# Transformer stages over 1024 tokens: routed expert feed-forward and two attentions

A Trainium2 kernel in raw Bass, and a series of changes to it. Each change is traced through the code, then its result is given.

The kernel keeps `x` in SBUF as two blocks of 512 tokens and runs the six entries of `STAGES` over it, the feed-forward stages with eight routed experts and the attention stages `attn0` and `attn1`. Each engine has its own program, and only semaphores order the engines. In `attn1` a block has 32 heads and eight groups of four: the tensor engine writes scores to bank `hd % 3`, the vector engine adds the bias and takes the minimum, and the scalar engine writes exponentials to a slot of `pb` and raises `exp_s`. `probs_turn` transposes that slot into bank 3, 4 or 6 and raises `t_ps`, and the scalar or vector engine copies the bank into `pbt`, raising `pta_s` or `ptd_s`. `pv(g)` multiplies a group into one half of bank 5 and raises `pv_ps`, and `out_t(g)` copies that half out and raises `ot_s`.

## The inputs

The reference program's inputs, by name, type and shape:

~~~text
L0_attn_Z_in: float32 [4, 256, 256]
L0_attn_A_l: float32 [32, 32]
L0_attn_r_l: float32 [1]
L0_attn_B_l: float32 [32, 32]
L0_attn_C_l: float32 [32, 32]
L0_ffn_rn_pre1: float32 [256]
L0_ffn_rn_pre2: float32 [256]
L0_ffn_rn_post1: float32 [256]
L0_ffn_rn_post2: float32 [256]
L0_ffn_rn_post: float32 [256]
L0_ffn_w_gate: float32 [256, 1024]
L0_ffn_w_up: float32 [256, 1024]
L0_ffn_w_down: float32 [1024, 256]
L0_ffn_router_w: float32 [256, 8]
L0_ffn_router_scale: float32 [256]
L0_ffn_per_expert_scale: float32 [8]
L0_ffn_we_gate: float32 [8, 256, 128]
L0_ffn_we_up: float32 [8, 256, 128]
L0_ffn_we_down: float32 [8, 128, 256]
L1_attn_w_dkv: float32 [128, 256]
L1_attn_w_q: float32 [256, 256]
L1_attn_w_uk: float32 [256, 128]
L1_attn_w_uv: float32 [256, 128]
L1_attn_w_o: float32 [256, 256]
L1_ffn_wg: float32 [256, 8]
L1_ffn_w1: float32 [8, 128, 256]
L1_ffn_w2: float32 [8, 256, 128]
~~~

## The kernel

This version passes the check below. Parts that the changes do not touch are left out, as marked.

~~~python
from collections import namedtuple
from contextlib import ExitStack
import concourse.bass as bass
from concourse import mybir
F32 = mybir.dt.float32
F32R = mybir.dt.float32r
U32 = mybir.dt.uint32
ALU = mybir.AluOpType
ACT = mybir.ActivationFunctionType
AX = mybir.AxisListType
P = 128
D = 256
TOKENS = 1024
TILES = TOKENS // P
BT = 4
BLK = BT * P
KC = D // P
E = 8
J0 = 8
U0 = J0 + E
U1 = E
LN_EPS = 1e-5
RMS_EPS = 1e-6
ROOT = float(D) ** -0.5
SA = 32
HEADS = 16
HD = D // HEADS
SLOT = 32
SEQ = 256
LAG = 2
STAGES = ["ffn0", "attn0", "ffn0", "ffn1", "attn1", "ffn1"]
WA = 2 * D + 2 * P + D + D + 2 * D
W_Q, W_C, W_K, W_V, W_O = 0, 2 * D, 3 * D, 4 * D, 5 * D
ROWS = 3 * HD
STEP = 64
Stage = namedtuple("Stage", "s kind p k before after d0 d1")
FAR = 3.0e38
NA = 3
N_SETUP = 6
def program(nc, x_in, w0, w1, wr, pre, posts, att0, r0, ident_in, cap_in, iota_in, wa, sel_in, bias_in, out,
            stages=STAGES):
    with ExitStack() as ctx:
        def sb(name, shape, dt=F32):
            return ctx.enter_context(nc.sbuf_tensor(name, shape, dt))
        def sem(name):
            return ctx.enter_context(nc.semaphore(name))
        ps = ctx.enter_context(nc.psum_tensor("ps", [P, 8, 512], F32))
# ... lines 48 to 53 left out
        NST = 2
# ... lines 55 to 100 left out
        pt = sb("pt", [SA, SA])
        macc1 = gel[:, :, :].rearrange("p s (t d) -> p (s t) d", d=D)
        mt = gel[:, :, :].rearrange("p s (c d) -> p s c d", c=2)
        att = act32[:, :, :].rearrange("p s (c d) -> p s c d", c=2)
        with ExitStack() as first:
            def sb0(name, shape, dt=F32R):
                return first.enter_context(nc.sbuf_tensor(name, shape, dt))
            w0u_h = sb0("w0u_h", [P, U0, KC, 2, P])
            w0u_l = sb0("w0u_l", [P, U0, KC, 2, P])
            w0d_h = sb0("w0d_h", [P, U0, D])
            w0d_l = sb0("w0d_l", [P, U0, D])
        wa_h = sb("wa_h", [P, WA], F32R)
        wa_l = sb("wa_l", [P, WA], F32R)
        sel = sb("sel", [P, 4, 4, P], F32R)
        bias = sb("bias", [P, 3 * P])
        ch = sb("ch", [P, BLK], F32R)
        cl = sb("cl", [P, BLK], F32R)
        qh = sb("qh", [P, 2, BLK], F32R)
        ql = sb("ql", [P, 2, BLK], F32R)
        kh, kl = ah, al
        qs = sb("qs", [P, HEADS // 2, BLK], F32R)
        ks = sb("ks", [P, HEADS // 2, BLK], F32R)
        va = sb("va", [P, BT, HEADS, SLOT])
        pb = sb("pb", [P, 3, 3 * P])
        pbt = sb("pbt", [P, 2, 4, 3 * P])
        wa_raw = va[:, :, :, :].rearrange("p t h s -> p (t h s)")[:, 0:WA]
        sel_raw = pbt[:, :, :, :].rearrange("p g j q -> p (g j q)")[:, 0:16 * P]
        ot = [b[:, :, :].rearrange("p s (g q) -> p (s g) q", q=SEQ) for b in (gel, act32)]
        on = comb[:, 0:2, :]
        oth = sb("oth", [P, 2, KC, P], F32R)
        otl = sb("otl", [P, 2, KC, P], F32R)
        mark = sb("mark", [P, 1])
        nmin = sb("nmin", [P, 4, 2])
        rec = sb("rec", [P, 2, HEADS])
        x_in_s = [sem(f"x_loaded{b}") for b in range(2)]
        ident_s = sem("ident_loaded")
        pre_s = sem("pre_weights_loaded")
        const_s = sem("consts_loaded")
        stage_s = [sem(f"stage_loaded{i}") for i in range(NST)]
# ... lines 140 to 157 left out
        down_s = sem("down_ready")
        acc_s = sem("moe_accumulated")
        h1_s = sem("hidden1_ready")
        ah1_s = sem("hidden1_hi_ready")
# ... lines 162 to 213 left out
        exp_s = sem("probs_ready")
        t_ps = sem("probs_t_in_psum")
        ptd_s = sem("probs_t_by_dve")
        pta_s = sem("probs_t_by_act")
        pv_ps = sem("pv_in_psum")
        ot_s = sem("out_t_ready")
        ob_ps = sem("out_back_in_psum")
        rec_s = sem("softmax_reciprocal")
# ... lines 222 to 229 left out
        for s, kind in enumerate(stages):
# ... lines 231 to 233 left out
            blocks[kind] += 2
        f0, norms = blocks["ffn0"], 2 * len(stages)
        routed = {}
        for st in plan:
            if st.kind.startswith("ffn"):
                for b in range(2):
                    routed[st.kind, st.k + b] = len(routed)
        def zt_count(p):
            return sum(1 for st in plan if st.kind != "attn0" for b in range(2) if st.p + b <= p)
        def units(st, b, kind):
            return {"ffn0": U0, "ffn1": U1}[kind] * ({"ffn0": st.d0, "ffn1": st.d1}[kind] + b * (st.kind == kind))
        def before(st, b):
            return st.kind if b else st.before
        blocks_before_attn1 = [st.d1 for st in plan if st.kind == "attn1"][0] if "attn1" in stages else 0
        def prepare_at(st, b):
            return 5 if b == 0 else 4
        last_ffn0 = max(st.s for st in plan if st.kind == "ffn0")
        WL = 4
        TK = 11
        by_act = (1, 3)
        def copied(hd):
            mine = [j for j in range(4) if (j in by_act) == (hd % 4 in by_act)]
            return pta_s if hd % 4 in by_act else ptd_s, len(mine) * (hd // 4) + mine.index(hd % 4) + 1
        def turn_bank(hd):
            return (3, 4, 6)[hd % 3]
        def out_bank(n, t):
            return 5 if t and n % 2 else 7
        @block.sync
        def _(sp):
            def load_x(b):
                sp.dma_start(x[:, BT * b:BT * (b + 1), :],
                             x_in[BLK * b:BLK * (b + 1), :].rearrange("(t p) d -> p t d", p=P)).then_inc(x_in_s[b], 16)
            load_x(0)
            for u in range(U0 + U1):
                if u >= NST:
                    sp.wait_ge(w_lo, u - NST + 1)
# ... lines 270 to 273 left out
            if "attn1" in stages:
                for b in range(2):
                    sp.wait_ge(x_s[b], last_ffn0 + 1)
                sp.dma_start(wa_raw, wa).then_inc(wa_s, 16)
                sp.dma_start(sel_raw, sel_in.rearrange("p a b c -> p (a b c)")).then_inc(sel_in_s, 16)
                sp.dma_start(bias[:, :], bias_in).then_inc(sel_in_s, 16)
            for b in range(2):
                sp.wait_ge(x_s[b], len(stages))
                sp.dma_start(out[BLK * b:BLK * (b + 1), :].rearrange("(t p) d -> p t d", p=P),
                             x[:, BT * b:BT * (b + 1), :]).then_inc(out_s, 16)
            sp.wait_ge(out_s, 32)
        @block.gpsimd
        def _(pool):
# ... lines 287 to 291 left out
            def ln_scale(p):
# ... lines 293 to 295 left out
                if kind == "ffn0":
                    mul, add = 1.0 + RMS_EPS, RMS_EPS * LN_EPS
                else:
                    mul, add = 1.0, LN_EPS
                pool.wait_ge(mv_s, p + 1)
                if p:
                    pool.wait_ge(zs_s, p)
                nc.gpsimd.tensor_scalar(zs_e[:, :], mv[:, :, 1], mul, add, ALU.mult, ALU.add).then_inc(zse_s, 1)
                pool.wait_ge(zse_s, p + 1)
                if p:
                    pool.wait_ge(z_s, p)
                nc.gpsimd.tensor_tensor(zs[:, :], zs_e[:, :], half[:, :], ALU.pow).then_inc(zs_s, 1)
            def rms(i, squares, ready, fb, mul, add):
                pool.wait_ge(squares, fb + 1)
                nc.gpsimd.tensor_scalar(ssq_e[:, i, :], ssq[:, i, :], mul, add, ALU.mult, ALU.add).then_inc(rms_e_s, 1)
                state["rms"] += 1
                pool.wait_ge(rms_e_s, state["rms"])
                nc.gpsimd.tensor_tensor(rinv[:, i, :], ssq_e[:, i, :], half[:, :], ALU.pow).then_inc(ready, 1)
            def moe_rms(fb):
                rms(1, msq_s, rm_s, fb, 1.0 / D, RMS_EPS)
            def sum_rms(fb):
                rms(2, csq_s, rc_s, fb, 4.0 / D, 4.0 * RMS_EPS)
# ... lines 318 to 357 left out
        def _(pe):
            def split3(o, lh, ll, rh, rl, start, stop, **kw):
                pe.matmul(o, lh, rh, start=start, stop=False, **kw)
                pe.matmul(o, ll, rh, start=False, stop=False, **kw)
                return pe.matmul(o, lh, rl, start=False, stop=stop, **kw)
            def transposes(p):
                pe.wait_ge(z_s, p + 1)
                if p == 0:
                    pe.wait_ge(ident_s, 16)
                for kc in range(KC):
                    for t in range(BT):
                        mm = pe.transpose(ps[:, kc, t * P:(t + 1) * P], z2[:, p % 2, t, kc * P:(kc + 1) * P],
                                          ident[:, :])
                mm.then_inc(zt_s, 1)
            def logits_t(which, bank, first):
                if first:
                    pe.wait_ge(wr_split, 1)
                for kc in range(KC):
                    mm = split3(ps[:, bank, :], wr_h[:, which, kc, :], wr_l[:, which, kc, :],
                                zh[:, kc, :], zl[:, kc, :], kc == 0, kc == KC - 1)
                mm.then_inc(lgt_ps_s, 1)
            def logits(bank, n):
                pe.wait_ge(lgt_s, n + 1)
                for t in range(BT):
                    mm = pe.transpose(ps[:, bank, t * E:(t + 1) * E], lgt[:, t * P:(t + 1) * P], ident[0:E, 0:E])
                mm.then_inc(lg_ps_s, 1)
            def left_downs(st, b):
                if before(st, b) == "ffn0":
                    for i in (LAG, 1):
                        down0(units(st, b, "ffn0") - i)
                if before(st, b) == "ffn1":
                    for i in (LAG, 1):
                        down1(units(st, b, "ffn1") - i)
            def block_start(st, b):
                if before(st, b) == "ffn0":
                    pe.wait_ge(prod_s, units(st, b, "ffn0") - 1)
                if before(st, b) == "ffn1":
                    pe.wait_ge(ah1_s, units(st, b, "ffn1"))
                if before(st, b) != "attn1":
                    transposes(st.p + b)
                left_downs(st, b)
            def split_ready(p):
                pe.wait_ge(zh_s, zt_count(p))
                pe.wait_ge(zl_s, zt_count(p))
            def ffn0(st):
                k = st.k
                for b in range(2):
                    for c in range(U0):
# ... lines 406 to 420 left out
                        if c == 1:
                            if before(st, b) == "attn0":
                                for i in range(2):
                                    pe.wait_ge(x_s[i], st.s)
                            elif fb:
                                pe.wait_ge(acc_s, E * fb - 1)
                            logits_t(0, 6, fb == 0)
                        if c == 3:
# ... lines 429 to 431 left out
            def down0(n):
# ... lines 433 to 435 left out
                if c == 0 and fb:
                    pe.wait_ge(acc_s, E * fb)
                if c == J0 and fb == 0 and "attn0" in stages:
                    pe.wait_ge(a0_set, 3)
# ... lines 440 to 443 left out
                if c >= J0 + 2:
                    pe.wait_ge(acc_s, E * fb + c - J0 - 1)
                base = 4 if c < J0 or (c - J0) % 2 else 6
                for t in range(BT):
# ... lines 448 to 452 left out
            def ffn1(st):
                k = st.k
                for b in range(2):
                    for c in range(U1):
                        n, fb = U1 * (k + b) + c, k + b
                        last_out = before(st, b) == "attn1"
                        if c == 0:
# ... lines 460 to 464 left out
                            if before(st, b) == "ffn0":
                                pe.wait_ge(prod_s, U0 * f0)
                            if fb:
                                pe.wait_ge(tk, TK * routed["ffn1", fb - 1] + 1)
# ... lines 469 to 488 left out
            def down1(n):
                c, slot = n % U1, (U0 * f0 + n) % NA
                pe.wait_ge(al1_s, n + 1)
                if f0 or n >= 2:
                    pe.wait_ge(acc_s, E * f0 + n - 1)
                if "attn1" in stages and n == U1 * 2:
                    pe.wait_ge(yt_s, 8)
                for t in range(BT):
# ... lines 497 to 500 left out
            def attn1(st):
                p = st.p
                for b in range(2):
# ... lines 504 to 531 left out
                        w = W_K + m * P
                        split3(ps[:, 5 + m, :], wa_h[:, w:w + P], wa_l[:, w:w + P], ch[:, :], cl[:, :], True, True)\
                            .then_inc(k_ps, 1)
                    for t in range(BT):
                        mm = split3(ps[:, 7 * (1 - t // 2), (t % 2) * D:(t % 2 + 1) * D], ch[:, t * P:(t + 1) * P],
                                    cl[:, t * P:(t + 1) * P], wa_h[:, W_V:W_V + D], wa_l[:, W_V:W_V + D], True, True)
                    mm.then_inc(v_ps, 1)
                    for s in range(4, HEADS):
                        stack(b, s)
                    pe.wait_ge(sta_s, 8 * (b + 1))
                    pe.wait_ge(std_s, 8 * (b + 1))
                    pe.wait_ge(v_s, b + 1)
                    for hb in range(2 * HEADS):
                        hd = 2 * HEADS * b + hb
                        scores(hd)
                        if hb >= 2:
                            probs_turn(hd - 2)
                        if hb % 4 == 3 and hb >= 7:
                            pv(hd // 4 - 1)
                        for i, (at, step) in enumerate(zip((5, 7, 10, 12, 14), 2 * (out_back, out_turn, out_project))):
                            if hb == HEADS + at:
                                step(2 * b, i // 3)
                    probs_turn(2 * HEADS * (b + 1) - 2)
                    probs_turn(2 * HEADS * (b + 1) - 1)
                    out_project(2 * b, 1)
                    if b == 0 or st.after:
                        transposes(p + b + 1)
                    pv(8 * (b + 1) - 1)
                if st.after != "ffn1":
                    for step in (out_back, out_turn, out_project):
                        step(3, 0)
                        step(3, 1)
            def stack(b, s):
                half, i = divmod(s, HEADS // 2)
                m, pair = divmod(i, 4)
                if half == 0:
                    pe.wait_ge(qh_s, 2 * b + m + 1)
                    pe.wait_ge(ql_s, 2 * b + m + 1)
                else:
                    pe.wait_ge(kh_s, 2 * b + m + 1)
                    pe.wait_ge(kl_s, 2 * b + m + 1)
                if s == 2:
                    pe.wait_ge(ql_s, 2 * b + 2)
                if s == 3 and b == 0:
                    pe.wait_ge(acc_s, E * f0 + U1 * blocks_before_attn1)
                if s >= 4:
                    done = (HEADS * b + s - 4) // 2 + 1
                    pe.wait_ge(std_s if s % 2 else sta_s, done)
                hi, lo = (qh, ql) if half == 0 else (kh, kl)
                pe.matmul(ps[:, 1 + s % 4, :], sel[:, 2 * half, pair, :], hi[:, m, :], start=True, stop=False)
                pe.matmul(ps[:, 1 + s % 4, :], sel[:, 2 * half + 1, pair, :], lo[:, m, :], start=False, stop=True)\
                  .then_inc(st_ps, 1)
            def scores(hd):
                t0, h = (hd // HEADS % 2) * SEQ, hd % HEADS
                r0, r1 = STEP * (h % 2), STEP * (h % 2) + ROWS
                if hd >= 3:
                    pe.wait_ge(exp_s, hd - 2)
                pe.matmul(ps[:, hd % 3, 0:P], qs[r0:r1, h // 2, t0:t0 + P], ks[r0:r1, h // 2, t0:t0 + P],
                          start=True, stop=True)
                pe.matmul(ps[:, hd % 3, P:3 * P], qs[r0:r1, h // 2, t0 + P:t0 + 2 * P],
                          ks[r0:r1, h // 2, t0:t0 + 2 * P], start=True, stop=True).then_inc(s_ps, 1)
            def probs_turn(hd):
                pe.wait_ge(exp_s, hd + 1)
                if hd >= 3:
                    pe.wait_ge(*copied(hd - 3))
                for c in range(3):
                    mm = pe.transpose(ps[:, turn_bank(hd), c * P:(c + 1) * P], pb[:, hd % 3, c * P:(c + 1) * P],
                                      ident[:, :])
                mm.then_inc(t_ps, 1)
            def pv(g):
                n, gi = divmod(g, 4)
                for j in (2, 3):
                    pe.wait_ge(*copied(4 * g + j))
                if g >= 2:
                    pe.wait_ge(ot_s, g - 1)
                for c in range(2):
                    for j in range(4):
                        o = ps[SLOT * j:SLOT * (j + 1), 5, g % 2 * SEQ + c * P:(g % 2 + 1) * SEQ]
                        mm = pe.matmul(o, va[:, 2 * (n % 2) + c, 4 * gi + j, :],
                                       pbt[:, g % 2, j, c * SEQ:SEQ + c * P], start=c == 0, stop=c == 1,
                                       skip_group_check=True, tile_position=(0, SLOT * j))
                mm.then_inc(pv_ps, 1)
            def out_back(n, t):
                pe.wait_ge(ot_s, 4 * (n + 1))
                if n:
                    pe.wait_ge(yt_s, 2 * n + t * (1 - n % 2))
                elif t:
                    pe.wait_ge(yt_s, 1)
                else:
                    pe.wait_ge(v_s, 1)
# ... lines 622 to 625 left out
            def out_turn(n, t):
                pe.wait_ge(on_s, 2 * n + t + 1)
                for kc in range(KC):
                    mm = pe.transpose(ps[:, out_bank(n, t), kc * P:(kc + 1) * P], on[:, t, kc * P:(kc + 1) * P],
                                      ident[:, :])
                mm.then_inc(o2_ps, 1)
            def out_project(n, t):
                pe.wait_ge(oth_s, 2 * n + t + 1)
                pe.wait_ge(otl_s, 2 * n + t + 1)
                for kc in range(KC):
                    w = W_O + kc * D
                    mm = split3(ps[:, out_bank(n, t), 0:D], oth[:, t, kc, :], otl[:, t, kc, :],
                                wa_h[:, w:w + D], wa_l[:, w:w + D], kc == 0, kc == KC - 1)
                mm.then_inc(y_ps, 1)
            def attn0(st):
# ... lines 641 to 643 left out
                for b in range(2):
# ... lines 645 to 659 left out
                    else:
                        pe.wait_ge(acc_s, E * st.d0)
                    for i in range(2):
                        pe.wait_ge(px_s, k + 2 * b + i + 1)
# ... lines 664 to 667 left out
                    if b:
                        pe.wait_ge(x_s[0], st.s + 1)
                        if st.after:
                            pe.wait_ge(mt_s, k + 4)
# ... lines 672 to 689 left out
        def _(act):
# ... lines 691 to 702 left out
            def z_hi(p):
                act.wait_ge(zt_s, zt_count(p))
                for kc in range(KC):
                    a = nc.scalar.activation(zh[:, kc, :], ps[:, kc, :], ACT.Copy)
                a.then_inc(zh_s, 1)
            def squares(i, src, wait, before, done, fb):
                act.wait_ge(*wait)
                if before[1]:
                    act.wait_ge(*before)
                for t in range(BT):
                    a = nc.scalar.activation(sq[:, t, :], src(t), ACT.Square, accum_out=ssq[:, i, t:t + 1])
                a.then_inc(done, 1)
            def logits_t_out(n, bank):
                act.wait_ge(lgt_ps_s, n + 1)
                nc.scalar.activation(lgt, ps[0:E, bank, :], ACT.Copy).then_inc(lgt_s, 1)
            def exps(n):
                act.wait_ge(lsh_s, n + 1)
                nc.scalar.activation(lex[:, :, :], lsh[:, :, :], ACT.Exp).then_inc(lex_s, 1)
            def gelu(n):
                act.wait_ge(gu_s, n + 1)
                if n >= 2:
                    act.wait_ge(prod_s, n - 1)
                nc.scalar.activation(gel[:, n % 2, :], ps[:, 2 * (n % 2), :], ACT.Gelu_apprx_tanh).then_inc(gelu_s, 1)
            def act_hi(n):
                act.wait_ge(prod_s, n + 1)
                if n >= NA:
                    act.wait_ge(down_s, n - NA + 1)
                nc.scalar.activation(ah[:, n % NA, :], act32[:, n % 2, :], ACT.Copy).then_inc(ah_s, 1)
            def moe_squares(fb):
                squares(1, lambda t: macc[:, t, :], (acc_s, E * (fb + 1)), (dsq_s, fb + 1), msq_s, fb)
            def sum_squares(fb):
                squares(2, lambda t: comb[:, t, :], (comb_s, fb + 1), (msq_s, fb + 1), csq_s, fb)
            def left_hi(st, b):
                if before(st, b) == "ffn0":
                    act_hi(units(st, b, "ffn0") - 1)
# ... lines 738 to 769 left out
            def ffn1(st):
                p, k = st.p, st.k
                for b in range(2):
                    for c in range(U1):
                        n, fb = U1 * (k + b) + c, k + b
                        if c == 0:
                            left_hi(st, b)
# ... lines 777 to 785 left out
                        if n >= 2:
                            act.wait_ge(al1_s, n - 1)
                        elif n == 0 and f0:
                            act.wait_ge(al_s, U0 * f0)
                        if c == 0 and before(st, b) == "attn1":
                            act.wait_ge(ob_ps, 8)
                        nc.scalar.activation(act32[:, n % 2, :], ps[:, n % 3, :], ACT.Relu)
                        nc.scalar.activation(ah[:, (U0 * f0 + n) % NA, :], ps[:, n % 3, :], ACT.Relu).then_inc(ah1_s, 1)
                        if c == 2:
                            exps(routed["ffn1", fb])
                        if before(st, b) == "ffn0" and c == 1:
                            moe_squares(f0 - 1)
                        if before(st, b) == "ffn0" and c == 4:
                            sum_squares(f0 - 1)
                        if fb == 1 and c == 2 and "attn1" in stages:
                            act.wait_ge(wa_s, 16)
# ... lines 802 to 806 left out
            def attn1(st):
                p = st.p
                for b in range(2):
                    if b == 0:
                        z_hi(p)
                    for m in range(2):
                        act.wait_ge(q_ps, 2 * b + m + 1)
                        nc.scalar.activation(qh[:, m, :], ps[:, 2 + m, :], ACT.Copy, scale=-(HD ** -0.5))\
                          .then_inc(qh_s, 1)
                        if b and m == 0:
                            out_hi(1, 0)
                            out_hi(1, 1)
                    act.wait_ge(c_ps, b + 1)
                    nc.scalar.activation(ch[:, :], ps[:, 0, :], ACT.Copy).then_inc(ch_s, 1)
                    for m in range(2):
                        act.wait_ge(k_ps, 2 * b + m + 1)
                        nc.scalar.activation(kh[:, m, :], ps[:, 5 + m, :], ACT.Copy).then_inc(kh_s, 1)
                    for s in range(0, HEADS, 2):
                        act.wait_ge(st_ps, HEADS * b + s + 1)
                        dst = (qs if s < HEADS // 2 else ks)[:, s % (HEADS // 2), :]
                        nc.scalar.activation(dst, ps[:, 1 + s % 4, :], ACT.Copy).then_inc(sta_s, 1)
                    for hb in range(2 * HEADS):
                        hd = 2 * HEADS * b + hb
                        if hb == HEADS + 8:
                            out_hi(2 * b, 0)
                        if hb == HEADS + 15:
                            out_hi(2 * b, 1)
                        act.wait_ge(sm_s, hd + 1)
                        if hd >= 3:
                            act.wait_ge(t_ps, hd - 2)
                        nc.scalar.activation(pb[:, hd % 3, 0:P], ps[:, hd % 3, 0:P], ACT.Exp,
                                             bias=nmin[:, hd % 4, 0:1], scale=-1.0)
                        nc.scalar.activation(pb[:, hd % 3, P:3 * P], ps[:, hd % 3, P:3 * P], ACT.Exp,
                                             bias=nmin[:, hd % 4, 1:2], scale=-1.0).then_inc(exp_s, 1)
                        if hb >= 3 and (hd - 3) % 4 in by_act:
                            probs_t(hd - 3)
                        if hb % 4 == 0 and hb >= 8:
                            out_t(hd // 4 - 2)
                    out_t(8 * (b + 1) - 2)
                    for i in (3, 2, 1):
                        if (4 - i) in by_act:
                            probs_t(2 * HEADS * (b + 1) - i)
                    if b == 0 or st.after:
                        z_hi(p + b + 1)
                    out_t(8 * (b + 1) - 1)
                if st.after != "ffn1":
                    out_hi(3, 0)
                    out_hi(3, 1)
            def probs_t(hd):
                act.wait_ge(t_ps, hd + 1)
                if hd >= 8:
                    act.wait_ge(pv_ps, hd // 4 - 1)
                nc.scalar.activation(pbt[:, hd // 4 % 2, hd % 4, :], ps[:, turn_bank(hd), 0:3 * P], ACT.Copy)\
                  .then_inc(pta_s, 1)
            def out_t(g):
                act.wait_ge(pv_ps, g + 1)
                if g >= 8:
                    act.wait_ge(ob_ps, 2 * (g // 4 - 1))
                nc.scalar.activation(ot[g // 4 % 2][:, g % 4, :], ps[:, 5, g % 2 * SEQ:(g % 2 + 1) * SEQ], ACT.Copy).then_inc(ot_s, 1)
            def out_hi(n, t):
                act.wait_ge(o2_ps, 2 * n + t + 1)
                nc.scalar.activation(oth[:, t, :, :].rearrange("p c q -> p (c q)"), ps[:, out_bank(n, t), 0:D], ACT.Copy)\
                  .then_inc(oth_s, 1)
# ... lines 870 to 905 left out
        def _(dve):
            steps = {"tk": 0}
            step = sem("setup_dve")
            V = nc.vector
# ... lines 910 to 923 left out
            def router_weights():
# ... lines 925 to 927 left out
                for kc in range(KC):
                    V.tensor_scalar(wr_raw[:, 0, kc, :], wr_raw[:, 0, kc, :], pre_c[:, 2, kc:kc + 1], ROOT,
                                    ALU.mult, ALU.mult).then_inc(step, 1)
                dve.wait_ge(step, KC)
                V.tensor_copy(wr_h[:, :, :, 0:E], wr_raw[:, :, :, :]).then_inc(step, 1)
# ... lines 933 to 935 left out
            def ln_stats(p):
# ... lines 937 to 939 left out
                else:
                    dve.wait_ge(x_s[b], p // 2)
                for t in range(BT):
                    i = V.bn_stats(bn[:, t, :], x[:, BT * b + t, :])
# ... lines 944 to 964 left out
            def z_lo(p):
                dve.wait_ge(zh_s, zt_count(p))
                for kc in range(KC):
                    i = V.tensor_tensor(zl[:, kc, :], ps[:, kc, :], zh[:, kc, :].bitcast(F32), ALU.subtract)
                i.then_inc(zl_s, 1)
            def tstep(i):
                i.then_inc(tk, 1)
                steps["tk"] += 1
            def tdone():
                dve.wait_ge(tk, steps["tk"])
# ... lines 975 to 996 left out
            def expert_weights(n, kind, slot):
# ... lines 998 to 1011 left out
                else:
                    V.tensor_scalar(gs1[:, :, :], gs[:, :, :], 1.0, None, ALU.add).then_inc(step, 1)
                    steps["f1"] = steps.get("f1", 0) + 1
                    dve.wait_ge(step, 1 + KC + 2 * steps["f1"] - 1)
# ... lines 1016 to 1019 left out
            def accumulate(sums, ready, count, total, e, base, slot, n_tk):
                dve.wait_ge(ready, count)
                if e == 0:
                    dve.wait_ge(tk, n_tk)
                if total:
                    dve.wait_ge(acc_s, total)
                for t in range(BT):
                    o = ps[:, base + t // 2, (t % 2) * D:(t % 2 + 1) * D]
                    a = aff[:, slot, t, e:e + 1]
                    if e == 0:
                        i = V.tensor_scalar(sums[:, t, :], o, a, None, ALU.mult)
                    else:
                        i = V.scalar_tensor_tensor(sums[:, t, :], o, a, sums[:, t, :], ALU.mult, ALU.add)
                i.then_inc(acc_s, 1)
            def acc0(n):
                fb, c = divmod(n, U0)
                if c < J0:
                    return
                e = c - J0
                if e == 0 and fb:
                    dve.wait_ge(mn_s, fb)
                accumulate(macc, down_s, n + 1, E * fb + e, e, 6 if e % 2 == 0 else 4, fb % 2,
                           TK * (routed["ffn0", fb] + 1))
            def product(n):
                dve.wait_ge(gelu_s, n + 1)
                if n >= 2:
                    dve.wait_ge(ah_s, n - 1)
                    dve.wait_ge(al_s, n - 1)
                V.tensor_tensor(act32[:, n % 2, :], gel[:, n % 2, :], ps[:, 2 * (n % 2) + 1, :], ALU.mult)\
                 .then_inc(prod_s, 1)
            def act_lo(n):
                dve.wait_ge(ah_s, n + 1)
                if n >= NA:
                    dve.wait_ge(down_s, n - NA + 1)
                V.tensor_tensor(al[:, n % NA, :], act32[:, n % 2, :], ah[:, n % NA, :].bitcast(F32), ALU.subtract)\
                 .then_inc(al_s, 1)
            def dense_norm(fb):
                dve.wait_ge(rd_s, fb + 1)
                if fb:
                    dve.wait_ge(fin_s, fb)
                for t in range(BT):
                    i = V.scalar_tensor_tensor(comb[:, t, :], ps[:, 4 + t // 2, (t % 2) * D:(t % 2 + 1) * D],
                                               rinv[:, 0, t:t + 1], post_b[:, 0:D], ALU.mult, ALU.mult)
                i.then_inc(dn_s, 1)
            def moe_norm(fb):
                dve.wait_ge(rm_s, fb + 1)
                dve.wait_ge(dn_s, fb + 1)
                if fb:
                    dve.wait_ge(x_s[(fb - 1) % 2], x_count(fb - 1))
                for t in range(BT):
                    i = V.scalar_tensor_tensor(tmp[:, t, :], macc[:, t, :], rinv[:, 1, t:t + 1],
                                               post_b[:, D:2 * D], ALU.mult, ALU.mult)
                i.then_inc(mn_s, 1)
                dve.wait_ge(mn_s, fb + 1)
                V.tensor_tensor(comb[:, :, :], comb[:, :, :], tmp[:, :, :], ALU.add).then_inc(comb_s, 1)
            def finish0(fb, b):
                dve.wait_ge(rc_s, fb + 1)
# ... lines 1077 to 1082 left out
                xb = x[:, BT * b:BT * (b + 1), :]
                V.tensor_tensor(xb, xb, tmp[:, :, :], ALU.add).then_inc(x_s[b], 1)
            def x_count(fb):
                return [st.s for st in plan if st.kind == "ffn0" and st.k == fb // 2 * 2][0] + 1
            def left_lo(st, b):
                left_acc(st, b, 3)
                if before(st, b) == "ffn0":
                    act_lo(units(st, b, "ffn0") - 1)
            def left_acc(st, b, i):
                if before(st, b) == "ffn0":
                    acc0(units(st, b, "ffn0") - i)
                if before(st, b) == "ffn1":
                    acc1(units(st, b, "ffn1") - i)
            def prepare(p, part):
                if p < norms:
                    (normalise if part else ln_stats)(p)
# ... lines 1099 to 1142 left out
            def ffn1(st):
                p, k = st.p, st.k
                for b in range(2):
                    for c in range(U1):
                        n, fb = U1 * (k + b) + c, k + b
                        after_ffn0, after_attn1 = (before(st, b) == kind for kind in ("ffn0", "attn1"))
                        if c == 0:
# ... lines 1150 to 1159 left out
                        if c >= 3:
                            acc1(n - 3)
                        if c == 1 and after_attn1:
                            out_add(st.p - 2, 3, 0)
                            out_add(st.p - 2, 3, 1)
                        if c == 1:
                            shift_logits(routed["ffn1", fb], 3, 4)
                        if c == 2 and after_ffn0:
                            moe_norm(f0 - 1)
                        if c == 2:
                            expert_weights(routed["ffn1", fb], "ffn1", fb % 2)
                        if c == 5 and after_ffn0:
                            finish0(f0 - 1, 1)
                        first = prepare_at(st, b)
                        if c == first or c == first + 1:
                            prepare(p + b + 1, c - first)
                if st.after is None:
                    for i in (3, 2, 1):
                        acc1(U1 * (k + 2) - i)
            def stage_of(fb):
                return [st.s for st in plan if st.kind == "ffn1" and st.k == fb // 2 * 2][0]
            def acc1(n):
                fb, e = divmod(n, U1)
                b = fb % 2
                if e == 0 and fb:
                    dve.wait_ge(x_s[1 - b], stage_of(fb - 1) + 1)
                elif e == 0 and f0:
                    dve.wait_ge(prod_s, U0 * f0)
                if e == 0 and fb == 2 and "attn1" in stages:
                    dve.wait_ge(ob_ps, 6)
                accumulate(macc1, down1_s, n + 1, E * f0 + n, e, 6 - 2 * (n % 2), b, TK * (routed["ffn1", fb] + 1))
                if e == E - 1:
                    dve.wait_ge(acc_s, E * f0 + n + 1)
                    xb = x[:, BT * b:BT * (b + 1), :]
                    V.scalar_tensor_tensor(xb, macc1[:, :, :], 0.5, xb, ALU.mult, ALU.add).then_inc(x_s[b], 1)
            def attn1(st):
                p = st.p
                for b in range(2):
                    left_acc(st, b, 3)
                    z_lo(p + b)
                    if b:
                        out_norm(1, 0)
                        out_norm(1, 1)
                    for m in range(2):
                        dve.wait_ge(qh_s, 2 * b + m + 1)
                        V.scalar_tensor_tensor(ql[:, m, :], ps[:, 2 + m, :], -(HD ** -0.5), qh[:, m, :].bitcast(F32),
                                               ALU.mult, ALU.subtract).then_inc(ql_s, 1)
                        if b:
                            for t in range(2):
                                if m:
# ... lines 1210 to 1224 left out
                    for t in range(BT):
                        v = ps[:, 7 * (1 - t // 2), (t % 2) * D:(t % 2 + 1) * D].rearrange("p (h d) -> p h d", d=HD)
                        i = V.tensor_copy(va[:, t, :, 0:HD], v)
                    i.then_inc(v_s, 1)
                    for s in range(5, HEADS, 2):
                        stack_out(b, s)
                    for hb in range(2 * HEADS):
                        hd = 2 * HEADS * b + hb
                        if hb in (HEADS + 6, HEADS + 13):
                            out_norm(2 * b, hb // (HEADS + 13))
                        if hb == HEADS + 9:
                            out_lo(2 * b, 0)
                        if hb == HEADS + 11:
                            out_add(p, 2 * b, 0)
                        bias_min(hd)
                        if hb >= 3 and (hd - 3) % 4 not in by_act:
                            probs_t(hd - 3)
                        if hb == 6 or hb == 10:
                            prepare(p + b + 1, hb // 8)
                    for i in (3, 2, 1):
                        if (4 - i) not in by_act:
                            probs_t(2 * HEADS * (b + 1) - i)
                    out_lo(2 * b, 1)
                    out_add(p, 2 * b, 1)
                if st.after != "ffn1":
                    for t in range(2):
                        out_norm(3, t)
                    for t in range(2):
                        out_lo(3, t)
                    for t in range(2):
                        out_add(p, 3, t)
            def stack_out(b, s):
                dve.wait_ge(st_ps, HEADS * b + s + 1)
                V.tensor_copy((qs if s < HEADS // 2 else ks)[:, s % (HEADS // 2), :], ps[:, 1 + s % 4, :])\
                 .then_inc(std_s, 1)
            def bias_min(hd):
                dve.wait_ge(s_ps, hd + 1)
                if hd >= 4:
                    dve.wait_ge(exp_s, hd - 3)
                if hd == 0:
                    dve.wait_ge(sel_in_s, 32)
                for c, (lo, hi) in enumerate(((0, P), (P, 3 * P))):
                    s = ps[:, hd % 3, lo:hi]
                    i = V.tensor_tensor_reduce(s, s, bias[:, lo:hi], 1.0, FAR, ALU.add, ALU.min,
                                               nmin[:, hd % 4, c:c + 1])
                i.then_inc(sm_s, 1)
            def probs_t(hd):
                dve.wait_ge(t_ps, hd + 1)
                if hd >= 8:
                    dve.wait_ge(pv_ps, hd // 4 - 1)
                V.tensor_copy(pbt[:, hd // 4 % 2, hd % 4, :], ps[:, turn_bank(hd), 0:3 * P]).then_inc(ptd_s, 1)
            def out_norm(n, t):
                c = 2 * n + t + 1
# ... lines 1278 to 1283 left out
                V.tensor_tensor(on[:, t, :].rearrange("p (h d) -> p h d", d=HD), o[:, :, 0:HD],
                                rec[:, t, :].rearrange("p (h o) -> p h o", o=1).broadcast_to([P, HEADS, HD]),
                                ALU.mult).then_inc(on_s, 1)
            def out_lo(n, t):
                dve.wait_ge(oth_s, 2 * n + t + 1)
                V.tensor_tensor(otl[:, t, :, :].rearrange("p c q -> p (c q)"), ps[:, out_bank(n, t), 0:D],
                                oth[:, t, :, :].rearrange("p c q -> p (c q)").bitcast(F32), ALU.subtract)\
                 .then_inc(otl_s, 1)
            def out_add(p, n, t):
                c = 2 * n + t + 1
                dve.wait_ge(y_ps, c)
                xt = x[:, 2 * n + t, :]
                V.tensor_tensor(xt, xt, ps[:, out_bank(n, t), 0:D], ALU.add).then_inc(yt_s, 1)
                if t == 1 and n % 2:
                    dve.wait_ge(yt_s, c)
                    V.memset(mark[:, :], 0.0).then_inc(x_s[n // 2], 1)
            def attn0_setup():
                dve.wait_ge(const_s, 16 * N_SETUP)
                for t in range(2):
                    i = V.tensor_scalar(m0[:, t, :], ident[:, :], r0c[:, 0:1], None, ALU.mult)
                i.then_inc(a0_set, 1)
                dve.wait_ge(a0_set, 1)
                V.tensor_copy(m0[0:SA, 0, 0:SA], a0[:, 0:SA]).then_inc(a0_set, 1)
                dve.wait_ge(pt_ps_s, 1)
                V.tensor_copy(pt[:, :], ps[0:SA, 7, 0:SA]).then_inc(a0_set, 1)
            def attn0(st):
# ... lines 1310 to 1313 left out
                for b in range(2):
# ... lines 1315 to 1323 left out
                    for i in range(2):
                        xb = x[:, 4 * b + 2 * i:4 * b + 2 * i + 2, :]
                        V.tensor_tensor(xb, xb, z[:, 2 * i:2 * i + 2, :], ALU.add).then_inc(xz_s, 1)
                    for i in range(2):
                        dve.wait_ge(att_s, k + 2 * b + i + 1)
# ... lines 1329 to 1336 left out
                    for i in range(2):
# ... lines 1338 to 1341 left out
                        V.tensor_tensor(xb, xb, ps[:, 6 + i, :].rearrange("p (t d) -> p t d", t=2), ALU.add)\
                         .then_inc(x_s[b] if i else upd_s, 1)
                    if b == 0:
                        prepare(p + 2, 0)
# ... lines 1346 to 1354 left out
def kernel(**inputs):
# ... lines 1356 to 1387 left out
    arrays = {
        "x": a["L0_attn_Z_in"].reshape(TOKENS, D), "w0": w0, "w1": w1, "wr": wr, "pre": pre, "posts": posts,
        "att0": att0, "r0": a["L0_attn_r_l"], "ident": np.eye(P, dtype=np.float32), "cap": cap,
        "iota": np.tile(np.arange(E, dtype=np.float32), BT), "wa": wa, "sel": sel, "bias": bias,
# ... lines 1392 to 1394 left out
    args = [nc.dram_tensor(f"in_{k}_dram", v.shape, mybir.dt.from_np(v.dtype), kind="ExternalInput").ap()
            for k, v in arrays.items()]
    out = nc.dram_tensor("out_dram", (TOKENS, D), F32, kind="ExternalOutput").ap()
# ... lines 1398 to 1401 left out
~~~

## The check

Each version is built for the chip and then run in the instruction-level simulator with its race detector on. The run must end, and the outputs must be finite and agree with the reference within bounds. A version can fail by a data race (a PSUM bank conflict among them), a semaphore race, a deadlock, NaN or inf, wrong values, a read of memory that it has not written, or a refusal by the build. The simulator fills memory that was never written with NaN and refuses most reads of bytes that still belong to an earlier tile.

## Change 1, to the kernel above

~~~diff
--- before.py
+++ after.py
@@ -121,7 +121,7 @@
         qs = sb("qs", [P, HEADS // 2, BLK], F32R)
         ks = sb("ks", [P, HEADS // 2, BLK], F32R)
         va = sb("va", [P, BT, HEADS, SLOT])
-        pb = sb("pb", [P, 3, 3 * P])
+        pb = sb("pb", [P, 4, 3 * P])
         pbt = sb("pbt", [P, 2, 4, 3 * P])
         wa_raw = va[:, :, :, :].rearrange("p t h s -> p (t h s)")[:, 0:WA]
         sel_raw = pbt[:, :, :, :].rearrange("p g j q -> p (g j q)")[:, 0:16 * P]
@@ -250,7 +250,7 @@
         last_ffn0 = max(st.s for st in plan if st.kind == "ffn0")
         WL = 4
         TK = 11
-        by_act = (1, 3)
+        by_act = (0, 2)
         def copied(hd):
             mine = [j for j in range(4) if (j in by_act) == (hd % 4 in by_act)]
             return pta_s if hd % 4 in by_act else ptd_s, len(mine) * (hd // 4) + mine.index(hd % 4) + 1
@@ -544,18 +544,19 @@
                     for hb in range(2 * HEADS):
                         hd = 2 * HEADS * b + hb
                         scores(hd)
-                        if hb >= 2:
-                            probs_turn(hd - 2)
-                        if hb % 4 == 3 and hb >= 7:
-                            pv(hd // 4 - 1)
+                        if hb >= 3:
+                            probs_turn(hd - 3)
+                        if hb % 4 == 0 and hb >= 8:
+                            pv(hd // 4 - 2)
                         for i, (at, step) in enumerate(zip((5, 7, 10, 12, 14), 2 * (out_back, out_turn, out_project))):
                             if hb == HEADS + at:
                                 step(2 * b, i // 3)
-                    probs_turn(2 * HEADS * (b + 1) - 2)
-                    probs_turn(2 * HEADS * (b + 1) - 1)
+                    for i in (3, 2, 1):
+                        probs_turn(2 * HEADS * (b + 1) - i)
                     out_project(2 * b, 1)
                     if b == 0 or st.after:
                         transposes(p + b + 1)
+                    pv(8 * (b + 1) - 2)
                     pv(8 * (b + 1) - 1)
                 if st.after != "ffn1":
                     for step in (out_back, out_turn, out_project):
@@ -595,7 +596,7 @@
                 if hd >= 3:
                     pe.wait_ge(*copied(hd - 3))
                 for c in range(3):
-                    mm = pe.transpose(ps[:, turn_bank(hd), c * P:(c + 1) * P], pb[:, hd % 3, c * P:(c + 1) * P],
+                    mm = pe.transpose(ps[:, turn_bank(hd), c * P:(c + 1) * P], pb[:, hd % 4, c * P:(c + 1) * P],
                                       ident[:, :])
                 mm.then_inc(t_ps, 1)
             def pv(g):
@@ -827,27 +828,27 @@
                         nc.scalar.activation(dst, ps[:, 1 + s % 4, :], ACT.Copy).then_inc(sta_s, 1)
                     for hb in range(2 * HEADS):
                         hd = 2 * HEADS * b + hb
+                        if hb >= 4 and hd % 4 in by_act:
+                            probs_t(hd - 4)
                         if hb == HEADS + 8:
                             out_hi(2 * b, 0)
                         if hb == HEADS + 15:
                             out_hi(2 * b, 1)
                         act.wait_ge(sm_s, hd + 1)
-                        if hd >= 3:
-                            act.wait_ge(t_ps, hd - 2)
-                        nc.scalar.activation(pb[:, hd % 3, 0:P], ps[:, hd % 3, 0:P], ACT.Exp,
+                        if hd >= 4:
+                            act.wait_ge(t_ps, hd - 3)
+                        nc.scalar.activation(pb[:, hd % 4, 0:P], ps[:, hd % 3, 0:P], ACT.Exp,
                                              bias=nmin[:, hd % 4, 0:1], scale=-1.0)
-                        nc.scalar.activation(pb[:, hd % 3, P:3 * P], ps[:, hd % 3, P:3 * P], ACT.Exp,
+                        nc.scalar.activation(pb[:, hd % 4, P:3 * P], ps[:, hd % 3, P:3 * P], ACT.Exp,
                                              bias=nmin[:, hd % 4, 1:2], scale=-1.0).then_inc(exp_s, 1)
-                        if hb >= 3 and (hd - 3) % 4 in by_act:
-                            probs_t(hd - 3)
                         if hb % 4 == 0 and hb >= 8:
                             out_t(hd // 4 - 2)
-                    out_t(8 * (b + 1) - 2)
-                    for i in (3, 2, 1):
+                    for i in (4, 3, 2, 1):
                         if (4 - i) in by_act:
                             probs_t(2 * HEADS * (b + 1) - i)
                     if b == 0 or st.after:
                         z_hi(p + b + 1)
+                    out_t(8 * (b + 1) - 2)
                     out_t(8 * (b + 1) - 1)
                 if st.after != "ffn1":
                     out_hi(3, 0)
@@ -1237,11 +1238,11 @@
                         if hb == HEADS + 11:
                             out_add(p, 2 * b, 0)
                         bias_min(hd)
-                        if hb >= 3 and (hd - 3) % 4 not in by_act:
-                            probs_t(hd - 3)
+                        if hb >= 4 and hd % 4 not in by_act:
+                            probs_t(hd - 4)
                         if hb == 6 or hb == 10:
                             prepare(p + b + 1, hb // 8)
-                    for i in (3, 2, 1):
+                    for i in (4, 3, 2, 1):
                         if (4 - i) not in by_act:
                             probs_t(2 * HEADS * (b + 1) - i)
                     out_lo(2 * b, 1)
~~~

The change gives pb four slots, sets by_act to (0, 2), and makes probs_turn, pv, probs_t and the tail out_t run later. Two things are to be checked: whether exp writes a pb slot only after probs_turn has read its former head, and whether pv(g) writes PSUM bank 5 only after out_t(g - 1) has read it, the tail included.

The exponentials of head hd go to `pb[:, hd % 4, 0:P]` and its neighbour after `act.wait_ge(t_ps, hd - 3)`. The tensor engine turns heads 0 to 28 of a block in the loop and 29, 30, 31 after it, so `t_ps` counts heads. A count of hd - 3 means that `probs_turn(hd - 4)`, the last reader of that slot, is done. The first place holds.

`pv(g)` writes one half of bank 5, and `out_t(g - 1)` reads the other half. Its wait `pe.wait_ge(ot_s, g - 1)` reaches `out_t(g - 2)`, not `out_t(g - 1)`. In the tail of block 0 the scalar engine's order is `probs_t(28)`, `probs_t(30)`, `z_hi`, `out_t(6)`, `out_t(7)`. `pv(7)` follows `pv(6)` directly and waits for `ot_s` at 6, `pta_s` at 16 from `probs_t(30)` and `ptd_s` at 16 from the vector engine. All three can be reached before `out_t(6)`.

Once `pv(6)` raises `pv_ps` to 7, `out_t(6)` can read bank 5 while `pv(7)` writes it. The Trainium skill's page on PSUM says that the hardware does not arbitrate such a pair, even on disjoint columns.

Verdict: it fails with a data race.

Result: the version failed with a data race.

~~~text
PsumBankConflict: PSUM bank conflict (core 0): Activation READ(ps) and the earlier PE WRITE(ps) both use PSUM bank 5, partitions 0-31, and nothing orders them: the earlier instruction is PE instruction #2306 and engine Activation is only synchronized with PE instructions through #2301. Two engines may not access one 2048-byte PSUM bank within the same 32-partition quadrant at the same time, reads included and whether or not their bytes overlap (here partitions 0-31 on PE and 0-127 on Activation): the bank is one single-ported RAM per partition and the hardware does not arbitrate. On trn2 the NEFF runs to completion and NRT reports TRAINIUM_NC_ERROR_TYPE_PSUM_COLLISION (NRT_EXEC_COMPLETED_WITH_ERR, code 1004), a colliding read can return corrupted data and a colliding Activation or DVE write is mostly dropped; measured for every pairing of a PE write, an Activation read or write and a DVE read or write in one block, clean across quadrants and across banks. Order the two with a semaphore wait, or put them on different banks. (neuron-cc's scheduler fences such pairs, in a pass concourse does not run; Tile serializes the accesses to each PSUM bank.)
[cut]
~~~

## Change 2, to the kernel above

~~~diff
--- before.py
+++ after.py
@@ -121,7 +121,7 @@
         qs = sb("qs", [P, HEADS // 2, BLK], F32R)
         ks = sb("ks", [P, HEADS // 2, BLK], F32R)
         va = sb("va", [P, BT, HEADS, SLOT])
-        pb = sb("pb", [P, 3, 3 * P])
+        pb = sb("pb", [P, 4, 3 * P])
         pbt = sb("pbt", [P, 2, 4, 3 * P])
         wa_raw = va[:, :, :, :].rearrange("p t h s -> p (t h s)")[:, 0:WA]
         sel_raw = pbt[:, :, :, :].rearrange("p g j q -> p (g j q)")[:, 0:16 * P]
@@ -544,18 +544,19 @@
                     for hb in range(2 * HEADS):
                         hd = 2 * HEADS * b + hb
                         scores(hd)
-                        if hb >= 2:
-                            probs_turn(hd - 2)
-                        if hb % 4 == 3 and hb >= 7:
-                            pv(hd // 4 - 1)
+                        if hb >= 3:
+                            probs_turn(hd - 3)
+                        if hb % 4 == 0 and hb >= 8:
+                            pv(hd // 4 - 2)
                         for i, (at, step) in enumerate(zip((5, 7, 10, 12, 14), 2 * (out_back, out_turn, out_project))):
                             if hb == HEADS + at:
                                 step(2 * b, i // 3)
-                    probs_turn(2 * HEADS * (b + 1) - 2)
-                    probs_turn(2 * HEADS * (b + 1) - 1)
+                    for i in (3, 2, 1):
+                        probs_turn(2 * HEADS * (b + 1) - i)
                     out_project(2 * b, 1)
                     if b == 0 or st.after:
                         transposes(p + b + 1)
+                    pv(8 * (b + 1) - 2)
                     pv(8 * (b + 1) - 1)
                 if st.after != "ffn1":
                     for step in (out_back, out_turn, out_project):
@@ -595,15 +596,15 @@
                 if hd >= 3:
                     pe.wait_ge(*copied(hd - 3))
                 for c in range(3):
-                    mm = pe.transpose(ps[:, turn_bank(hd), c * P:(c + 1) * P], pb[:, hd % 3, c * P:(c + 1) * P],
+                    mm = pe.transpose(ps[:, turn_bank(hd), c * P:(c + 1) * P], pb[:, hd % 4, c * P:(c + 1) * P],
                                       ident[:, :])
                 mm.then_inc(t_ps, 1)
             def pv(g):
                 n, gi = divmod(g, 4)
                 for j in (2, 3):
                     pe.wait_ge(*copied(4 * g + j))
-                if g >= 2:
-                    pe.wait_ge(ot_s, g - 1)
+                if g:
+                    pe.wait_ge(ot_s, g)
                 for c in range(2):
                     for j in range(4):
                         o = ps[SLOT * j:SLOT * (j + 1), 5, g % 2 * SEQ + c * P:(g % 2 + 1) * SEQ]
@@ -827,6 +828,8 @@
                         nc.scalar.activation(dst, ps[:, 1 + s % 4, :], ACT.Copy).then_inc(sta_s, 1)
                     for hb in range(2 * HEADS):
                         hd = 2 * HEADS * b + hb
+                        if hb >= 4 and hd % 4 in by_act:
+                            probs_t(hd - 4)
                         if hb == HEADS + 8:
                             out_hi(2 * b, 0)
                         if hb == HEADS + 15:
@@ -848,6 +851,7 @@
                             probs_t(2 * HEADS * (b + 1) - i)
                     if b == 0 or st.after:
                         z_hi(p + b + 1)
+                    out_t(8 * (b + 1) - 2)
                     out_t(8 * (b + 1) - 1)
                 if st.after != "ffn1":
                     out_hi(3, 0)
@@ -1237,11 +1241,11 @@
                         if hb == HEADS + 11:
                             out_add(p, 2 * b, 0)
                         bias_min(hd)
-                        if hb >= 3 and (hd - 3) % 4 not in by_act:
-                            probs_t(hd - 3)
+                        if hb >= 4 and hd % 4 not in by_act:
+                            probs_t(hd - 4)
                         if hb == 6 or hb == 10:
                             prepare(p + b + 1, hb // 8)
-                    for i in (3, 2, 1):
+                    for i in (4, 3, 2, 1):
                         if (4 - i) not in by_act:
                             probs_t(2 * HEADS * (b + 1) - i)
                     out_lo(2 * b, 1)
~~~

The change gives pb four slots, delays probs_turn and pv, adds probs_t and out_t calls on the scalar engine, moves the vector engine's probs_t, and makes pv wait for ot_s at g. Two things are to be checked: whether probs_turn reads the pb slot that exp wrote for its head, and whether pta_s and ot_s rise once for each copy that their waits count.

`probs_turn` now reads `pb[:, hd % 4, c * P:(c + 1) * P]`, while the untouched exponentials write `pb[:, hd % 3, 0:P]` and `pb[:, hd % 3, P:3 * P]`. Heads 0, 1 and 2 agree. Head 3 is written to slot 0 and read from slot 3, which `hd % 3` never reaches. The first place fails: head 3 is turned from a slot that no exponential wrote.

The scalar loop keeps `if hb >= 3 and (hd - 3) % 4 in by_act:` and gains `if hb >= 4 and hd % 4 in by_act:`. The old line calls `probs_t(1)` at the end of trip 4, and the new one calls it again at the start of trip 5. Both wait for `t_ps` at 2 and write `pbt[:, 0, 1, :]`, with no wait on `pta_s` between them: two unordered writes of one buffer. A chip is exposed too, because the first copy raises `pta_s` to 1, which lets `probs_turn(4)` rewrite bank 4 under the second copy.

The detector meets this at trip 5. The read of slot 3 is a separate fault, of contents and not of order, and the repeated `out_t(6)` comes only at the block's end.

Verdict: it fails with a data race.

Result: the version failed with a data race.

~~~text
RaceCondition: Single-core race (core 0)
WRITE(pbt) without proper synchronization with prior op WRITE(pbt) which is Activation instruction #332, but this WRITE is only synchronized with Activation instructions through #325.
Prior Instruction I-4890 : ACT Activation wait:S[probs_t_in_psum]>=2 out=[dt.float32@pbt_set+384:[[3072, 128], [1, 384]]] in=[dt.float32@ps_set+2048:[[4096, 128], [1, 384]], 0, 1, 0] func=ActivationFunctionType.Copy  update:S[probs_t_by_act]++1
Current Instruction I-4892 : ACT Activation wait:S[probs_t_in_psum]>=2 out=[dt.float32@pbt_set+384:[[3072, 128], [1, 384]]] in=[dt.float32@ps_set+2048:[[4096, 128], [1, 384]], 0, 1, 0] func=ActivationFunctionType.Copy  update:S[probs_t_by_act]++1
~~~

## Change 3, to the kernel above

~~~diff
--- before.py
+++ after.py
@@ -121,7 +121,7 @@
         qs = sb("qs", [P, HEADS // 2, BLK], F32R)
         ks = sb("ks", [P, HEADS // 2, BLK], F32R)
         va = sb("va", [P, BT, HEADS, SLOT])
-        pb = sb("pb", [P, 3, 3 * P])
+        pb = sb("pb", [P, 4, 3 * P])
         pbt = sb("pbt", [P, 2, 4, 3 * P])
         wa_raw = va[:, :, :, :].rearrange("p t h s -> p (t h s)")[:, 0:WA]
         sel_raw = pbt[:, :, :, :].rearrange("p g j q -> p (g j q)")[:, 0:16 * P]
@@ -551,11 +551,12 @@
                         for i, (at, step) in enumerate(zip((5, 7, 10, 12, 14), 2 * (out_back, out_turn, out_project))):
                             if hb == HEADS + at:
                                 step(2 * b, i // 3)
-                    probs_turn(2 * HEADS * (b + 1) - 2)
-                    probs_turn(2 * HEADS * (b + 1) - 1)
+                    for i in (3, 2, 1):
+                        probs_turn(2 * HEADS * (b + 1) - i)
                     out_project(2 * b, 1)
                     if b == 0 or st.after:
                         transposes(p + b + 1)
+                    pv(8 * (b + 1) - 2)
                     pv(8 * (b + 1) - 1)
                 if st.after != "ffn1":
                     for step in (out_back, out_turn, out_project):
@@ -595,15 +596,15 @@
                 if hd >= 3:
                     pe.wait_ge(*copied(hd - 3))
                 for c in range(3):
-                    mm = pe.transpose(ps[:, turn_bank(hd), c * P:(c + 1) * P], pb[:, hd % 3, c * P:(c + 1) * P],
+                    mm = pe.transpose(ps[:, turn_bank(hd), c * P:(c + 1) * P], pb[:, hd % 4, c * P:(c + 1) * P],
                                       ident[:, :])
                 mm.then_inc(t_ps, 1)
             def pv(g):
                 n, gi = divmod(g, 4)
                 for j in (2, 3):
                     pe.wait_ge(*copied(4 * g + j))
-                if g >= 2:
-                    pe.wait_ge(ot_s, g - 1)
+                if g:
+                    pe.wait_ge(ot_s, g)
                 for c in range(2):
                     for j in range(4):
                         o = ps[SLOT * j:SLOT * (j + 1), 5, g % 2 * SEQ + c * P:(g % 2 + 1) * SEQ]
@@ -827,27 +828,27 @@
                         nc.scalar.activation(dst, ps[:, 1 + s % 4, :], ACT.Copy).then_inc(sta_s, 1)
                     for hb in range(2 * HEADS):
                         hd = 2 * HEADS * b + hb
+                        if hb >= 4 and hd % 4 in by_act:
+                            probs_t(hd - 4)
                         if hb == HEADS + 8:
                             out_hi(2 * b, 0)
                         if hb == HEADS + 15:
                             out_hi(2 * b, 1)
                         act.wait_ge(sm_s, hd + 1)
-                        if hd >= 3:
-                            act.wait_ge(t_ps, hd - 2)
-                        nc.scalar.activation(pb[:, hd % 3, 0:P], ps[:, hd % 3, 0:P], ACT.Exp,
+                        if hd >= 4:
+                            act.wait_ge(t_ps, hd - 3)
+                        nc.scalar.activation(pb[:, hd % 4, 0:P], ps[:, hd % 3, 0:P], ACT.Exp,
                                              bias=nmin[:, hd % 4, 0:1], scale=-1.0)
-                        nc.scalar.activation(pb[:, hd % 3, P:3 * P], ps[:, hd % 3, P:3 * P], ACT.Exp,
+                        nc.scalar.activation(pb[:, hd % 4, P:3 * P], ps[:, hd % 3, P:3 * P], ACT.Exp,
                                              bias=nmin[:, hd % 4, 1:2], scale=-1.0).then_inc(exp_s, 1)
-                        if hb >= 3 and (hd - 3) % 4 in by_act:
-                            probs_t(hd - 3)
                         if hb % 4 == 0 and hb >= 8:
                             out_t(hd // 4 - 2)
-                    out_t(8 * (b + 1) - 2)
-                    for i in (3, 2, 1):
+                    for i in (4, 3, 2, 1):
                         if (4 - i) in by_act:
                             probs_t(2 * HEADS * (b + 1) - i)
                     if b == 0 or st.after:
                         z_hi(p + b + 1)
+                    out_t(8 * (b + 1) - 2)
                     out_t(8 * (b + 1) - 1)
                 if st.after != "ffn1":
                     out_hi(3, 0)
@@ -1237,11 +1238,11 @@
                         if hb == HEADS + 11:
                             out_add(p, 2 * b, 0)
                         bias_min(hd)
-                        if hb >= 3 and (hd - 3) % 4 not in by_act:
-                            probs_t(hd - 3)
+                        if hb >= 4 and hd % 4 not in by_act:
+                            probs_t(hd - 4)
                         if hb == 6 or hb == 10:
                             prepare(p + b + 1, hb // 8)
-                    for i in (3, 2, 1):
+                    for i in (4, 3, 2, 1):
                         if (4 - i) not in by_act:
                             probs_t(2 * HEADS * (b + 1) - i)
                     out_lo(2 * b, 1)
~~~

The change gives pb four slots, moves probs_t and out_t later, makes pv wait for ot_s at g, and adds a probs_turn and a pv after the tensor engine's head loop. Two things are to be checked: whether loop and tail together turn each head once, so that t_ps counts heads, and whether they run pv once per group, so that pv_ps counts groups.

In the tensor engine's loop `if hb >= 2:` still calls `probs_turn(hd - 2)`, which covers heads 0 to 29 of a block. The new tail, `for i in (3, 2, 1):`, turns 29, 30 and 31. That is 33 turns for 32 heads, with head 29 turned twice.

In block 0 the first turn of head 29, at hb = 31, raises `t_ps` to 30. That releases the scalar engine's tail copy `probs_t(29)`, whose other wait is for `pv_ps` at 6, reached by `pv(5)` at hb = 27. It reads `turn_bank(29)`, bank 6. The second turn writes bank 6 again after waiting for `exp_s` at 30 and `copied(26)`, which is `ptd_s` at 14. Neither wait covers `probs_t(29)`, so a tensor write and a scalar read of bank 6 can overlap.

For the second place, the loop runs `pv(0)` to `pv(6)` and the tail `pv(6)` and `pv(7)`: nine raises of `pv_ps` for eight groups, so `out_t(7)` could pass before `pv(7)`. That fault comes later, because both tail `pv` calls stand behind the repeated turn.

Verdict: it fails with a data race.

Result: the version failed with a data race.

~~~text
PsumBankConflict: PSUM bank conflict (core 0): PE WRITE(ps) and the earlier Activation READ(ps) both use PSUM bank 6, partitions 0-31, and nothing orders them: the earlier instruction is Activation instruction #408 and engine PE is only synchronized with Activation instructions through #404. Two engines may not access one 2048-byte PSUM bank within the same 32-partition quadrant at the same time, reads included and whether or not their bytes overlap (here partitions 0-127 on Activation and 0-127 on PE): the bank is one single-ported RAM per partition and the hardware does not arbitrate. On trn2 the NEFF runs to completion and NRT reports TRAINIUM_NC_ERROR_TYPE_PSUM_COLLISION (NRT_EXEC_COMPLETED_WITH_ERR, code 1004), a colliding read can return corrupted data and a colliding Activation or DVE write is mostly dropped; measured for every pairing of a PE write, an Activation read or write and a DVE read or write in one block, clean across quadrants and across banks. Order the two with a semaphore wait, or put them on different banks. (neuron-cc's scheduler fences such pairs, in a pass concourse does not run; Tile serializes the accesses to each PSUM bank.)
[cut]
~~~

## Change 4, to the kernel above

~~~diff
--- before.py
+++ after.py
@@ -121,7 +121,7 @@
         qs = sb("qs", [P, HEADS // 2, BLK], F32R)
         ks = sb("ks", [P, HEADS // 2, BLK], F32R)
         va = sb("va", [P, BT, HEADS, SLOT])
-        pb = sb("pb", [P, 3, 3 * P])
+        pb = sb("pb", [P, 4, 3 * P])
         pbt = sb("pbt", [P, 2, 4, 3 * P])
         wa_raw = va[:, :, :, :].rearrange("p t h s -> p (t h s)")[:, 0:WA]
         sel_raw = pbt[:, :, :, :].rearrange("p g j q -> p (g j q)")[:, 0:16 * P]
@@ -544,18 +544,19 @@
                     for hb in range(2 * HEADS):
                         hd = 2 * HEADS * b + hb
                         scores(hd)
-                        if hb >= 2:
-                            probs_turn(hd - 2)
-                        if hb % 4 == 3 and hb >= 7:
-                            pv(hd // 4 - 1)
+                        if hb >= 3:
+                            probs_turn(hd - 3)
+                        if hb % 4 == 0 and hb >= 8:
+                            pv(hd // 4 - 2)
                         for i, (at, step) in enumerate(zip((5, 7, 10, 12, 14), 2 * (out_back, out_turn, out_project))):
                             if hb == HEADS + at:
                                 step(2 * b, i // 3)
-                    probs_turn(2 * HEADS * (b + 1) - 2)
-                    probs_turn(2 * HEADS * (b + 1) - 1)
+                    for i in (3, 2, 1):
+                        probs_turn(2 * HEADS * (b + 1) - i)
                     out_project(2 * b, 1)
                     if b == 0 or st.after:
                         transposes(p + b + 1)
+                    pv(8 * (b + 1) - 2)
                     pv(8 * (b + 1) - 1)
                 if st.after != "ffn1":
                     for step in (out_back, out_turn, out_project):
@@ -595,15 +596,15 @@
                 if hd >= 3:
                     pe.wait_ge(*copied(hd - 3))
                 for c in range(3):
-                    mm = pe.transpose(ps[:, turn_bank(hd), c * P:(c + 1) * P], pb[:, hd % 3, c * P:(c + 1) * P],
+                    mm = pe.transpose(ps[:, turn_bank(hd), c * P:(c + 1) * P], pb[:, hd % 4, c * P:(c + 1) * P],
                                       ident[:, :])
                 mm.then_inc(t_ps, 1)
             def pv(g):
                 n, gi = divmod(g, 4)
                 for j in (2, 3):
                     pe.wait_ge(*copied(4 * g + j))
-                if g >= 2:
-                    pe.wait_ge(ot_s, g - 1)
+                if g:
+                    pe.wait_ge(ot_s, g)
                 for c in range(2):
                     for j in range(4):
                         o = ps[SLOT * j:SLOT * (j + 1), 5, g % 2 * SEQ + c * P:(g % 2 + 1) * SEQ]
@@ -827,27 +828,27 @@
                         nc.scalar.activation(dst, ps[:, 1 + s % 4, :], ACT.Copy).then_inc(sta_s, 1)
                     for hb in range(2 * HEADS):
                         hd = 2 * HEADS * b + hb
+                        if hb >= 4 and hd % 4 in by_act:
+                            probs_t(hd - 4)
                         if hb == HEADS + 8:
                             out_hi(2 * b, 0)
                         if hb == HEADS + 15:
                             out_hi(2 * b, 1)
                         act.wait_ge(sm_s, hd + 1)
-                        if hd >= 3:
-                            act.wait_ge(t_ps, hd - 2)
-                        nc.scalar.activation(pb[:, hd % 3, 0:P], ps[:, hd % 3, 0:P], ACT.Exp,
+                        if hd >= 4:
+                            act.wait_ge(t_ps, hd - 3)
+                        nc.scalar.activation(pb[:, hd % 4, 0:P], ps[:, hd % 3, 0:P], ACT.Exp,
                                              bias=nmin[:, hd % 4, 0:1], scale=-1.0)
-                        nc.scalar.activation(pb[:, hd % 3, P:3 * P], ps[:, hd % 3, P:3 * P], ACT.Exp,
+                        nc.scalar.activation(pb[:, hd % 4, P:3 * P], ps[:, hd % 3, P:3 * P], ACT.Exp,
                                              bias=nmin[:, hd % 4, 1:2], scale=-1.0).then_inc(exp_s, 1)
-                        if hb >= 3 and (hd - 3) % 4 in by_act:
-                            probs_t(hd - 3)
                         if hb % 4 == 0 and hb >= 8:
                             out_t(hd // 4 - 2)
-                    out_t(8 * (b + 1) - 2)
-                    for i in (3, 2, 1):
+                    for i in (4, 3, 2, 1):
                         if (4 - i) in by_act:
                             probs_t(2 * HEADS * (b + 1) - i)
                     if b == 0 or st.after:
                         z_hi(p + b + 1)
+                    out_t(8 * (b + 1) - 2)
                     out_t(8 * (b + 1) - 1)
                 if st.after != "ffn1":
                     out_hi(3, 0)
@@ -1237,11 +1238,11 @@
                         if hb == HEADS + 11:
                             out_add(p, 2 * b, 0)
                         bias_min(hd)
-                        if hb >= 3 and (hd - 3) % 4 not in by_act:
-                            probs_t(hd - 3)
+                        if hb >= 4 and hd % 4 not in by_act:
+                            probs_t(hd - 4)
                         if hb == 6 or hb == 10:
                             prepare(p + b + 1, hb // 8)
-                    for i in (3, 2, 1):
+                    for i in (4, 3, 2, 1):
                         if (4 - i) not in by_act:
                             probs_t(2 * HEADS * (b + 1) - i)
                     out_lo(2 * b, 1)
~~~

The change gives pb four slots, makes probs_turn, pv, probs_t and the tail out_t run later, and makes pv wait for ot_s at g. Two things are to be checked: whether pv(g) and out_t(g - 1) can always proceed in the three engines' program orders, and whether exp writes pb[:, hd % 4, :] only after probs_turn(hd - 4) has read it.

In the loop of block 0 `pv(g)` stands at hb = 4g + 8 on the tensor engine. Its copies of heads 4g + 2 and 4g + 3 are issued at trips 4g + 6 and 4g + 7, and its `ot_s` count of g comes from `out_t(g - 1)` at trip 4g + 4. That call needs `pv(g - 1)`, also at trip 4g + 4, and the tensor engine's waits in that trip are on earlier trips of the other engines. `out_back(2 * b, 0)` at trip 21 needs the fourth `out_t`, issued at trip 20.

In the tail of block 0 `probs_turn(31)` needs `copied(28)`, which the vector engine's i = 4 supplies. `pv(6)` needs `out_t(5)` from trip 28. The scalar engine then runs `probs_t(29)`, `probs_t(31)`, `z_hi` and `out_t(6)`; `z_hi` needs the transposes that precede `pv(6)`. So `pv(6)`, `out_t(6)`, `pv(7)`, `out_t(7)` alternate without a circle and take bank 5 in turn; block 1 repeats this with g eight higher.

Turns cover heads 0 to 28 in the loop and 29 to 31 after it, each once. `act.wait_ge(t_ps, hd - 3)` therefore means that `probs_turn(hd - 4)`, the slot's former reader, has finished.

Verdict: it passes the check.

Result: the version passed the check.

## Change 5, on top of change 4

~~~diff
--- before.py
+++ after.py
@@ -250,7 +250,7 @@
         last_ffn0 = max(st.s for st in plan if st.kind == "ffn0")
         WL = 4
         TK = 11
-        by_act = (1, 3)
+        by_act = (3,)
         def copied(hd):
             mine = [j for j in range(4) if (j in by_act) == (hd % 4 in by_act)]
             return pta_s if hd % 4 in by_act else ptd_s, len(mine) * (hd // 4) + mine.index(hd % 4) + 1
~~~

The change sets by_act to (3,), so the scalar engine copies one head in four of the turned probabilities into pbt and the vector engine three. Two things are to be checked: whether the counts from copied match the order in which each engine raises pta_s and ptd_s, and whether pv's waits for j in (2, 3) cover all four heads of its group.

With `by_act = (3,)`, `copied` gives the scalar engine `mine` = [3] and a count of hd // 4 + 1; the vector engine gets [0, 1, 2] and 3 * (hd // 4) + index + 1. In the loops `probs_t(hd - 4)` is split on `hd % 4`, which equals the copied head's remainder. The scalar engine copies 3, 7, ..., 27 and then 31, eight per block. The vector engine copies 0, 1, 2, 4, 5, 6, ..., 26 and, from `for i in (4, 3, 2, 1):`, 28, 29, 30, so 24 per block. Head 32 opens block 1 with `ptd_s` at 25, the next count. Both sequences match.

`pv(g)` waits for j = 2, `ptd_s` at 3g + 3, and j = 3, `pta_s` at g + 1. Reaching 3g + 3 takes the completion of all three vector copies of every group up to g, so heads 0, 1 and 2 of the group are covered by one count and head 3 by the other.

The tail still moves: `probs_turn(31)` needs `ptd_s` at 22, raised by `probs_t(28)`, whose own turn ended the loop. `pv(7)` finds 24 and 8.

Verdict: it passes the check.

Result: the version passed the check.
